# A change to a kernel

A Trainium2 kernel in raw Bass. Each change is traced through the code before it is run; then its result is given, and at the end why.

## The inputs

From the reference program:

~~~python
kernel_name = 'mk_decoder_preln_d1_seqx_r8_ff6b5f'
~~~

The reference program's inputs, by name, type and shape:

~~~text
x: float32 [2, 512, 128]
ctx_768: float32 [2, 154, 96]
L0_attn_w_qkv: float32 [128, 384]
L0_attn_w_proj: float32 [128, 128]
L0_attn_b_proj: float32 [128]
L0_xattn_norm_g: float32 [128]
L0_xattn_norm_b: float32 [128]
L0_xattn_tnorm_g: float32 [96]
L0_xattn_tnorm_b: float32 [96]
L0_xattn_Wq: float32 [128, 128]
L0_xattn_bq: float32 [128]
L0_xattn_Wk: float32 [96, 128]
L0_xattn_bk: float32 [128]
L0_xattn_Wv: float32 [96, 128]
L0_xattn_bv: float32 [128]
L0_ffn_rw1: float32 [128, 512]
L0_ffn_rb1: float32 [512]
L0_ffn_rw2: float32 [512, 8]
L0_ffn_rb2: float32 [8]
L0_ffn_ew1: float32 [8, 128, 512]
L0_ffn_eb1: float32 [8, 512]
L0_ffn_ew2: float32 [8, 512, 128]
L0_ffn_eb2: float32 [8, 128]
~~~

## The kernel

This version passes the check below. Parts that the changes do not touch are left out, as marked.

~~~python
from contextlib import ExitStack
import concourse.bass as bass
import numpy as np
from concourse import mybir
F32 = mybir.dt.float32
F16 = mybir.dt.float16
BF16 = mybir.dt.bfloat16
I32 = mybir.dt.int32
U32 = mybir.dt.uint32
ALU = mybir.AluOpType
ACT = mybir.ActivationFunctionType
AX = mybir.AxisListType
P = 128
B = 2
L = 512
D = 128
H = 16
DH = D // H
TT = L // P
NT = B * TT
HG = 4
G = H // HG
KC = L // P
NC = 154
CD = 96
NCB = NC - P
CW = P + 32
E = 8
F = 512
M = F // P
CAP = 512
EPS = 1e-5
SCALE = float(DH) ** -0.5
NB = 3
NS = 3
NP = 2
LIMIT = 60.0
SHIFT = 64.0
WUP = 64.0
HUP = 4.0
FILL_0 = (1, 1, 2, 2, 2, 2, 1, 1, 1, 1, 1, 2, 1, 1, 1, 1, 1)
FILL_1 = (1, 0, 1, 0, 0, 1, 1, 0, 0, 0, 0, 1, 0, 1, 0, 0, 1, 0, 0, 1, 0, 0, 0, 1, 0, 0, 0, 1, 0, 1, 1, 1, 1, 0, 0, 0, 1, 1, 1)
FILL_2 = (2, 2, 2, 2, 2, 2, 2, 2, 1, 1, 1, 1, 1, 1, 1, 1, 1, 1, 1, 1, 1, 1, 1, 1, 1, 1, 1, 1, 2, 2, 2, 2, 2, 2, 2, 2, 2, 2, 4, 4)
VROWS = 42
def weave(main, filler, per):
    out = []
    for step in main:
        out.append(step)
        for _ in range(per):
            if filler:
                out.append(filler.pop(0))
    return out
def blend(main, filler, counts):
    out = []
    filler = list(filler)
    for i, step in enumerate(main):
        out.append(step)
        for _ in range(counts[i] if i < len(counts) else 0):
            if filler:
                out.append(filler.pop(0))
    return out + filler
def schedule():
    def attention(b):
        units = [(g, c) for g in range(G) for c in range(KC)]
        out = []
        for i, (g, c) in enumerate(units):
            out.append([("scores1", b, g, c)])
            if i > 0:
                out[-1].append(("values1", b, *units[i - 1]))
            if c == 0 and g > 0:
                out[-1].append(("out1", b, g - 1))
            if c == 1 and g > 0:
                out[-1].append(("heads1", b, g - 1))
            if i % 2 == 0:
                out[-1].append(("round", (b * len(units) + i) // 2))
            elif b * len(units) + i > 1:
                out[-1].append(("remainder", (b * len(units) + i) // 2 - 1))
        if b == B - 1:
            out[-1].append(("remainder", 2 * E - 1))
        return out + [[("values1", b, *units[-1]), ("out1", b, G - 1)], [("heads1", b, G - 1)]]
    def after_attention(b):
        return [("joined", b), ("project", b), ("norm2", b), ("root", b), ("scale2", b), ("turn2", b),
                ("query2", b), ("sizes", b + B)] + [("spread2", b, g) for g in range(G)] + \
               [("flag", b + B), ("guard", b + B)]
    def cross(b):
        out = []
        for g in range(G + 1):
            if g < G:
                out.append(("scores2", b, g))
            if g > 0:
                out += [("values2", b, g - 1), ("out2", b, g - 1)]
            if g > 1:
                out.append(("heads2", b, g - 2))
        return out + [("heads2", b, G - 1)]
    def router(b):
        return [("norm3", b), ("root", b), ("scale3", b), ("turn3", b)] + [("router_hidden", b, m) for m in range(M)] + \
               [("logits", b), ("places", b), ("gates", b), ("bias_out", b)]
    def experts(b):
        hidden = [("hidden", b, *divmod(k, M)) for k in range(E * M)]
        outs = [("expert_out", b, *divmod(k, TT)) for k in range(E * TT)]
        out = [("split3", b)]
        for k in range(E * M + 5):
            if k < E * M:
                out.append(hidden[k])
            if k >= 5:
                out.append(outs[k - 5])
        return out
    def flat(groups):
        return [s for g in groups for s in g]
    plan = [("norm1", 0), ("root", 0), ("scale1", 0), ("turn1", 0), ("qkv", 0), ("sizes", 0)] + \
           [("spread1", 0, g) for g in range(G)] + [("flag", 0), ("guard", 0)]
    early = [("norm1", 1), ("root", 1), ("scale1", 1), ("vectors",), ("turn1", 1), ("ctx_norm",),
             ("qkv", 1), ("ctx_root",), ("ctx_scale",), ("ctx_turn",), ("ctx_keys",), ("sizes", 1)] + \
            [("ctx_spread", g) for g in range(G)] + [("ctx_values",)] + \
            [("spread1", 1, g) for g in range(G)] + [("flag", 1), ("guard", 1)]
    plan += flat(blend(attention(0), [[s] for s in early], FILL_0))
    chain = after_attention(0) + cross(0) + router(0)
    plan += flat(blend([[s] for s in chain], attention(1), FILL_1))
    chain = after_attention(1) + cross(1) + router(1)
    plan += blend(chain, experts(0), FILL_2)
    plan += experts(1)
    return plan
BANKS = {
    "vectors": ["vecT"], "turn1": ["xT"], "qkv": ["q", "k", "v"], "spread1": ["sq", "sk"], "sizes": ["size"],
    "flag": ["flag"], "ctx_turn": ["cT"], "ctx_keys": ["k2"], "ctx_spread": ["sk2"],
    "ctx_values": ["v2a", "v2b"],
    "heads1": ["oT"], "joined": ["aT"], "project": ["proj"], "turn2": ["x2T"], "query2": ["q2"], "spread2": ["sq2"],
    "heads2": ["oT2"], "turn3": ["x3T"], "router_hidden": ["r"], "logits": ["lg"],
    "places": ["pos"], "gates": ["gT"], "bias_out": ["b2"], "hidden": ["h"],
}
def build(nc, x, ctx_in, w_qkv, w_proj, wq, rw1, rw2, ew1, ew2, eb2, wkv, vectors, rows, c_bias, c_full, c_half,
          out):
    plan = schedule()
# ... lines 134 to 151 left out
            normed_after[({"scale1": "xT", "scale2": "x2T", "scale3": "x3T"}[step[0]], step[1])] = normed_tiles
# ... lines 153 to 173 left out
    with ExitStack() as stack:
        def sb(name, shape, dt=F32):
            return stack.enter_context(nc.sbuf_tensor(name, shape, dt))
        def sem(name):
            return stack.enter_context(nc.semaphore(name))
# ... lines 179 to 187 left out
        ew2hi_s = sb("ew2hi_s", [P, E, F], F16)
        ew2lo_s = sb("ew2lo_s", [P, E, F], F16)
# ... lines 190 to 194 left out
        bias_s = sb("bias_s", [P, KC, L])
# ... lines 196 to 216 left out
        max_s = sb("max_s", [P, TT, H])
        maxhi_s = sb("maxhi_s", [H, L], F16)
        maxlo_s = sb("maxlo_s", [H, L], F16)
        q16_s = sb("q16_s", [P, B, G, L], F16)
        k16_s = sb("k16_s", [P, B, G, L], F16)
        kz_s = sb("kz_s", [P, 2, HG, L], F16)
        v_s = sb("v_s", [P, B, KC, H, 32])
        prob_s = sb("prob_s", [P, NP, HG, L])
        prob2_s = sb("prob2_s", [P, NP, HG, L])
        probb_s = sb("probb_s", [P, 2, L])
        o_s = sb("o_s", [P, 2, L])
        o2_s = sb("o2_s", [P, 2, L])
        rden_s = sb("rden_s", [P, 2, B * G, TT, HG])
        att_s = xn_s[:, :, :].rearrange("p (b t) d -> p b t d", b=B)
# ... lines 231 to 247 left out
        gatey_s = sb("gatey_s", [P, NT, E])
        gate2_s = sb("gate2_s", [P, NT, 2, E])
        keep_s = sb("keep_s", [P, NT, E])
        gateT_s = sb("gateT_s", [E, B, L])
        rT_s = prob2_s[:, 0, :, :]
        both_s = sb("both_s", [P, 4, M, L], F16)
        hhi_s, hlo_s = both_s[:, 0:2, :, :], both_s[:, 2:4, :, :]
        raw_s = both_s[:, 0:4, :, :].rearrange("p s m l -> p (s m l)").bitcast(F32).rearrange("p (s w) -> p s w", w=F)
        free_s = prob_s[:, :, :, :].rearrange("p s j l -> p (s j) l")
        h_s = free_s[:, 0:2, :]
        x3_s = free_s[:, 2:6, :].rearrange("p s l -> p (s l)").bitcast(F16).rearrange("p (b s l) -> p b s l", b=B, s=4)
        x3hi_s, x3lo_s = x3_s[:, :, 0, :], x3_s[:, :, 1, :]
        bank = [stack.enter_context(nc.psum_tensor(f"bank{i}", [P, 512], F32)) for i in range(NB)]
        sbank = [stack.enter_context(nc.psum_tensor(f"sbank{i}", [P, 512], F32)) for i in range(NS)]
        obank = stack.enter_context(nc.psum_tensor("obank", [P, 512], F32))
        obank2 = stack.enter_context(nc.psum_tensor("obank2", [P, 512], F32))
        in_x = sem("in_x")
        in_first = sem("in_first")
        in_attn = sem("in_attn")
        in_ctx = sem("in_ctx")
        in_cross = sem("in_cross")
# ... lines 269 to 276 left out
        y_full = sem("y_full")
        y_moved = sem("y_moved")
# ... lines 279 to 285 left out
        slot_used = sem("slot_used")
# ... lines 287 to 316 left out
        def bank_of(key):
            return bank[use[key] % NB]
        def take(pe, key):
            n = use[key]
            if n >= NB:
                pe.wait_ge(moved[n % NB], n // NB)
            return bank[n % NB]
        def filled(key):
            return full[use[key] % NB]
        def wait_full(eng, key):
            n = use[key]
            eng.wait_ge(full[n % NB], n // NB + 1)
            return bank[n % NB]
        def emptied(key):
            return moved[use[key] % NB]
        def wait_moved(eng, key):
            n = use[key]
            eng.wait_ge(moved[n % NB], n // NB + 1)
        def bias_pair(eng, arg, pair, done):
            slot = slot_no[arg]
            n = score_no[(*arg, 2 * pair + 1)]
            eng.wait_ge(s_moved[(n - 1) % NS], (n - 1) // NS + 1)
            eng.wait_ge(s_moved[n % NS], n // NS + 1)
            pr = prob_s[:, slot % NP, 2 * pair:2 * pair + 2, :]
            eng.tensor_tensor(pr, pr, bias_s[:, arg[2]:arg[2] + 1, :].to_broadcast([P, 2, L]), ALU.mult).then_inc(done, 1)
        def y_bank(b, e):
            return obank2 if b == 1 and e % 2 == 1 else obank
        def tiles(b):
            return slice(b * TT, (b + 1) * TT)
        def too_large(eng, call):
            wait_moved(eng, ("flag", call))
            return eng.value_load(flag_s[0:1, call:call + 1], min_val=0, max_val=64)
        def operands(call):
            b = call % B
            if call < B:
                return lambda r, g: q16_s[r, b, g, :], lambda r, g: k16_s[r, b, g, :], L
            return lambda r, g: q16_s[r, b, g, :], lambda r, g: k2_s[r, g, b, 0:NC], NC
        block = stack.enter_context(nc.Block())
        @block.sync
        def _(sp):
            sp.dma_start(x_s[:, 0:TT, :], x[0].rearrange("(t p) d -> p t d", p=P)).then_inc(in_x, 16)
            sp.dma_start(wqkv_s[:, :], w_qkv).then_inc(in_first, 16)
            sp.dma_start(half_s[:, :], c_half).then_inc(in_first, 16)
            sp.dma_start(x_s[:, TT:NT, :], x[1].rearrange("(t p) d -> p t d", p=P)).then_inc(in_x, 16)
            sp.dma_start(bias_s[:, :, :], c_bias).then_inc(in_attn, 16)
            sp.dma_start(vec_s[:, :], vectors).then_inc(in_ctx, 16)
            sp.dma_start(ctx_s[:, :, 0, :], ctx_in[:, 0:P, :].rearrange("b k c -> k b c")).then_inc(in_ctx, 16)
            sp.dma_start(ctx_s[0:NCB, :, 1, :], ctx_in[:, P:NC, :].rearrange("b k c -> k b c")).then_inc(in_ctx, 16)
            sp.dma_start(rows_s[:, :], rows.partition_broadcast(P)).then_inc(in_cross, 16)
            sp.dma_start(wkv_s[:, :], wkv).then_inc(in_cross, 16)
            sp.dma_start(wproj_s[:, :], w_proj).then_inc(in_cross, 16)
            sp.dma_start(wq_s[:, :], wq).then_inc(in_cross, 16)
            sp.dma_start(rw1_s[:, :], rw1).then_inc(in_router, 16)
            sp.dma_start(rw2_s[:, :, :], rw2.rearrange("(m p) e -> p m e", p=P)).then_inc(in_router, 16)
            sp.dma_start(eb2_s[:, :], eb2).then_inc(in_router, 16)
            def load_weights(k):
                e, second = divmod(k, 2)
                if k >= 4:
                    sp.wait_ge(weights_done, k - 3)
                if second:
                    sp.dma_start(raw_s[:, k % 4, :].rearrange("p (m c) -> p m c", m=M),
                                 ew2[e].rearrange("(m p) c -> p m c", p=P)).then_inc(in_raw[k % 4], 16)
                else:
                    sp.dma_start(raw_s[:, k % 4, :], ew1[e]).then_inc(in_raw[k % 4], 16)
            for k in range(4):
                load_weights(k)
            def place_keys(n):
                b, g = divmod(n, G)
                wait_moved(sp, ("sk", b, g))
                if n >= 2:
                    last = score_no[(*divmod(n - 2, G), KC - 1, HG - 1)]
                    sp.wait_ge(s_full[last % NS], last // NS + 1)
                for j in range(HG):
                    r = slice(32 * j, 32 * j + 32)
                    sp.dma_start(kz_s[r, n % 2, j, :], k16_s[r, b, g, :]).then_inc(kz_ready[n % 2], 16)
            sp.wait_ge(kz_zero, 1)
            for step in plan:
                if step[0] == "spread1" and step[1:] == (0, 0):
                    place_keys(0)
                if step[0] == "scores1" and step[3] == 0 and step[1:3] != (B - 1, G - 1):
                    place_keys(step[1] * G + step[2] + 1)
                if step[0] == "remainder" and step[1] + 4 < 2 * E:
                    load_weights(step[1] + 4)
                if step[0] == "guard":
                    call = step[1]
                    with sp.If(too_large(sp, call) > 0):
                        sp.wait_ge(halves[call], 2)
                        for part, half in enumerate((maxhi_s, maxlo_s)):
                            for g in range(G):
                                for j in range(HG):
                                    p = 32 * j + 3 * DH + part
                                    sp.dma_start(q16_s[p:p + 1, call % B, g, :],
                                                 half[HG * g + j:HG * g + j + 1, :]).then_inc(shifted[call], 16)
                if step[0] != "expert_out" or step[2:] != (E - 1, TT - 1):
                    continue
                b = step[1]
                sp.wait_ge(y_moved, (b + 1) * E)
                sp.dma_start(out[b].rearrange("(t p) d -> p t d", p=P), x1_s[:, tiles(b), :]).then_inc(stored, 16)
            sp.wait_ge(stored, 16 * B)
        @block.gpsimd
        def _(pool):
            pool.memset(kz_s[:, :, :, :], 0.0).then_inc(kz_zero, 1)
            pool.memset(ones_s[:, :], 1.0).then_inc(ones_done, 1)
            pool.memset(v_s[:, :, :, :, DH:32], 0.0).then_inc(zeroed, 1)
            pool.memset(v2a_s[:, :, :, DH:32], 0.0).then_inc(zeroed, 1)
            pool.memset(v2b_s[:, :, :, DH:32], 0.0).then_inc(zeroed, 1)
            pool.memset(mv_s[:, NT:NT + 4, :], 1.0).then_inc(pads, 1)
            pool.memset(ctxT4_s[:, :, :, :], 0.0).then_inc(pads, 1)
            pool.memset(ctxT_s[:, :, :], 0.0).then_inc(pads, 1)
            pool.memset(k2hi_s[:, :, :], 0.0).then_inc(pads, 1)
            pool.memset(k2lo_s[:, :, :], 0.0).then_inc(pads, 1)
            pool.wait_ge(zeroed, 3)
            pool.memset(v_s[:, :, :, :, DH:DH + 1], 1.0).then_inc(zeroed, 1)
            pool.memset(v2a_s[:, :, :, DH:DH + 1], 1.0).then_inc(zeroed, 1)
            pool.memset(v2b_s[:, :, :, DH:DH + 1], 1.0).then_inc(zeroed, 1)
            pool.wait_ge(in_x, 32)
            pool.wait_ge(in_cross, 16 * 4)
            def add_bias(b):
                pool.wait_ge(xn_done, normed_after[("xT", b)])
                for t in range(b * TT, (b + 1) * TT):
                    pool.tensor_tensor(x_s[:, t, :], x_s[:, t, :], bproj_s, ALU.add).then_inc(xb_done, 1)
            add_bias(0)
            for step in plan:
                if step[0] == "round":
                    k, = step[1:]
                    pool.wait_ge(in_raw[k % 4], 16 * (k // 4 + 1))
                    pool.tensor_scalar((ew1hi_s, ew2hi_s)[k % 2][:, k // 2, :], raw_s[:, k % 4, :], WUP, None,
                                       ALU.mult).then_inc(weights_hi, 1)
                if step[0] == "scores1" and slot_no[step[1:]] % 2 == 1:
                    slot = slot_no[step[1:]]
                    if slot == 1:
                        pool.wait_ge(in_attn, 16)
                    bias_pair(pool, step[1:], 1, biased_by_pool)
                if step == ("turn1", 1):
                    add_bias(1)
        @block.scalar
        def _(act):
            act.dma_start(full_s[:, :], c_full).then_inc(in_first, 16)
            act.preload_act_table_set("natural_log_exp_and_others")
            COL = {"eb1": 0, "rb1": E * M, "norm_g": E * M + M, "norm_b": E * M + M + 1,
                   "bq": E * M + M + 2, "bk": E * M + M + 3}
            def column(name, i=0):
                return col_s[:, COL[name] + i:COL[name] + i + 1]
            def move(key, dst, src, func=ACT.Copy, **kw):
                wait_full(act, key)
                act.activation(dst, src, func, **kw).then_inc(emptied(key), 1)
            roots = 0
            def root(ts):
                act.wait_ge(var_done, roots + 1)
                act.activation(rstd_s[:, ts, 1], rstd_s[:, ts, 0], ACT.Ln).then_inc(root_done, 1)
                act.wait_ge(root_done, 2 * roots + 1)
                act.activation(rstd_s[:, ts, 2], rstd_s[:, ts, 1], ACT.Exp, scale=-0.5).then_inc(root_done, 1)
                return roots + 1
            for step in plan:
# ... lines 471 to 489 left out
                elif stage == "qkv":
                    b, = arg
                    for key, hi in (("q", qhi_s), ("k", khi_s)):
                        ps = wait_full(act, (key, b))
                        act.activation(hi[:, b, :], ps[:, :], ACT.Copy).then_inc(hi_done, 1)
                    ps = bank_of(("v", b))
                    act.wait_ge(zeroed, 4)
# ... lines 497 to 509 left out
                    move(("sk2", g), k2_s[:, g, :, :],
                         bank_of(("sk2", g))[:, 0:B * CW].rearrange("p (b k) -> p b k", b=B),
                         ACT.Identity, bias=shift_s[:, 0:1])
                elif stage == "scores1":
                    b, g, c = arg
                    slot = slot_no[arg]
                    if slot >= NP:
                        act.wait_ge(slot_used, slot - NP + 1)
                    for j in range(HG):
                        n = score_no[(*arg, j)]
                        act.wait_ge(s_full[n % NS], n // NS + 1)
                        act.activation(prob_s[:, slot % NP, j, :], sbank[n % NS][:, :], ACT.Exp,
                                       scale=SCALE).then_inc(s_moved[n % NS], 1)
                elif stage == "scores2":
                    slot = slot2_no[arg]
                    if arg[0] > 0 and arg[1] == 0:
                        wait_full(act, ("lg", arg[0] - 1))
                    if slot >= NP:
                        act.wait_ge(slot2_used, slot - NP + 1)
                    for j in range(HG + 1):
                        n = score_no[(*arg, "x", j)]
                        act.wait_ge(s_full[n % NS], n // NS + 1)
                        dst = prob2_s[:, slot % NP, j, :] if j < HG else probb_s[:, slot % 2, :]
                        act.activation(dst, sbank[n % NS][:, :], ACT.Exp,
                                       scale=SCALE).then_inc(s_moved[n % NS], 1)
                elif stage == "out1":
                    b, g = arg
                    n = group_no[arg]
                    act.wait_ge(slot_used, slot_no[(b, g, KC - 1)] + 1)
                    if n >= 2:
                        wait_full(act, ("oT", *divmod(n - 2, G)))
# ... lines 541 to 563 left out
                elif stage == "places":
                    b, = arg
                    act.wait_ge(route_done, b + 1)
                    act.activation(pr_s[:, tiles(b), 1], pr_s[:, tiles(b), 0], ACT.Exp).then_inc(exp_done, 1)
                elif stage == "gates":
                    b, = arg
                    move(("gT", b), gateT_s[:, b, :], bank_of(("gT", b))[0:E, :])
                elif stage == "split3":
                    b, = arg
                    wait_moved(act, ("x3T", b))
                    act.wait_ge(slot_used, B * G * KC)
                    act.activation(x3hi_s[:, b, :], xT_s[:, b * L:(b + 1) * L], ACT.Copy).then_inc(x3_hi, 1)
                elif stage == "hidden":
                    b, e, m = arg
                    i = b * E + e
                    if m == 0:
                        if i < 2:
                            act.wait_ge(weights_done, 2 * E)
                        else:
                            act.wait_ge(y_full, i - 1)
                    k = i * M + m
                    if k >= 2:
                        act.wait_ge(h_split, k - 1)
                    ps = wait_full(act, ("h", b, e, m))
                    kw = dict(bias=column("eb1", e * M + m), scale=HUP / WUP)
                    act.activation(hhi_s[:, i % 2, m, :], ps[:, :], ACT.Relu, **kw)
                    act.activation(h_s[:, k % 2, :], ps[:, :], ACT.Relu, **kw).then_inc(emptied(("h", b, e, m)), 1)
        @block.vector
        def _(dve):
            counts = {"stats": 0, "aggr": 0, "rstd": 0, "root": 0, "hi": 0, "pick": 0, "gate": 0}
            def mean_var(src, rows, where):
                for i, s in enumerate(src):
                    dve.bn_stats(stats_s[0:rows[i], where + i, :], s).then_inc(stats_done, 1)
                counts["stats"] += len(src)
                dve.wait_ge(stats_done, counts["stats"])
                for i in range(len(src)):
                    dve.bn_aggr(mv_s[0:rows[i], where + i, :], stats_s[0:rows[i], where + i, :]).then_inc(aggr_done, 1)
                counts["aggr"] += len(src)
                dve.wait_ge(aggr_done, counts["aggr"])
            def step_rstd(ins):
                ins.then_inc(rstd_done, 1)
                counts["rstd"] += 1
                dve.wait_ge(rstd_done, counts["rstd"])
            def variance(ts, mul, add):
                dve.tensor_scalar(rstd_s[:, ts, 0], mv_s[:, ts, 1], mul, add, ALU.mult, ALU.add).then_inc(var_done, 1)
            def refine(ts):
                counts["root"] += 1
                dve.wait_ge(root_done, 2 * counts["root"])
                r = rstd_s[:, ts, 2]
                step_rstd(dve.tensor_tensor(rstd_s[:, ts, 1], r, r, ALU.mult))
                step_rstd(dve.scalar_tensor_tensor(out=rstd_s[:, ts, 3], in0=rstd_s[:, ts, 1], scalar=-0.5,
                                                   in1=rstd_s[:, ts, 0], op0=ALU.mult, op1=ALU.mult))
                step_rstd(dve.scalar_tensor_tensor(out=r, in0=rstd_s[:, ts, 3], scalar=1.5, in1=r,
                                                   op0=ALU.add, op1=ALU.mult))
            def measure(b, src, mul=1.0, add=EPS):
                ts = tiles(b)
                mean_var([src[:, t, :] for t in range(ts.start, ts.stop)], [P] * TT, ts.start)
                variance(ts, mul, add)
            def normalise(b, src):
                ts = tiles(b)
                refine(ts)
                for t in range(ts.start, ts.stop):
                    dve.tensor_scalar(xn_s[:, t, :], src[:, t, :], mv_s[:, t, 0:1], rstd_s[:, t, 2:3],
                                      ALU.subtract, ALU.mult).then_inc(xn_done, 1)
            def heads(key, kind, den, n, b, g):
                ps = wait_full(dve, (key, b, g))[:, :].rearrange("p (t j r) -> p t j r", t=TT, j=HG)
                dve.reciprocal(rden_s[:, kind, n, :, :], ps[:, :, :, DH]).then_inc(den, 1)
                dve.wait_ge(den, n + 1)
                dst = att_s[:, b, :, g * 32:(g + 1) * 32].rearrange("p t (j d) -> p t j d", j=HG)
                dve.tensor_tensor(dst, ps[:, :, :, 0:DH], rden_s[:, kind, n, :, :].unsqueeze(3).to_broadcast([P, TT, HG, DH]),
                                  ALU.mult).then_inc(emptied((key, b, g)), 1)
            def pick_step(ins):
                ins.then_inc(pick_done, 1)
                counts["pick"] += 1
                dve.wait_ge(pick_done, counts["pick"])
            def gate_step(ins):
                ins.then_inc(gate_done, 1)
                counts["gate"] += 1
                dve.wait_ge(gate_done, counts["gate"])
            for step in plan:
# ... lines 644 to 652 left out
                elif stage == "qkv":
                    b, = arg
                    for key, hi, lo in (("q", qhi_s, qlo_s), ("k", khi_s, klo_s)):
                        counts["hi"] += 1
                        dve.wait_ge(hi_done, counts["hi"])
                        dve.tensor_tensor(lo[:, b, :], bank_of((key, b))[:, :], hi[:, b, :],
                                          ALU.subtract).then_inc(emptied((key, b)), 1)
# ... lines 660 to 676 left out
                elif stage == "flag":
                    call, = arg
                    ps = wait_full(dve, ("flag", call))
                    dve.tensor_copy(flag_s[0:1, call:call + 1], ps[0:1, 0:1]).then_inc(emptied(("flag", call)), 1)
                elif stage == "guard":
                    call, = arg
# ... lines 683 to 722 left out
                elif stage == "ctx_keys":
                    counts["hi"] += 1
                    dve.wait_ge(hi_done, counts["hi"])
                    bkc = E * M + M + 3
                    ps = bank_of(("k2",))[:, 0:B * CW].rearrange("p (b k) -> p b k", b=B)[:, :, 0:NC]
# ... lines 728 to 740 left out
                elif stage == "scores1":
                    b, g, c = arg
                    slot = slot_no[arg]
                    if slot == 0:
                        dve.wait_ge(in_attn, 16)
                    for pair in range(2 if slot % 2 == 0 else 1):
                        bias_pair(dve, arg, pair, biased)
# ... lines 748 to 782 left out
                elif stage == "query2":
                    b, = arg
                    gc = E * M + M
                    counts["hi"] += 1
                    dve.wait_ge(hi_done, counts["hi"])
                    dve.scalar_tensor_tensor(out=qlo_s[:, b, :], in0=bank_of(("q2", b))[:, :],
                                             scalar=col_s[:, gc + 2:gc + 3], in1=qhi_s[:, b, :], op0=ALU.add,
# ... lines 790 to 815 left out
                elif stage == "places":
# ... lines 817 to 828 left out
                    dve.tensor_scalar(keep_s[:, ts, :], ps[:, 0:TT * E].rearrange("p (t e) -> p t e", t=TT), float(CAP),
                                      None, ALU.is_lt).then_inc(emptied(("pos", b)), 1)
                    wait_moved(dve, ("pos", b))
                    dve.scalar_tensor_tensor(out=gatey_s[:, ts, :], in0=gate2_s[:, ts, 0, :], scalar=1.0 / (WUP * HUP),
                                             in1=keep_s[:, ts, :], op0=ALU.mult, op1=ALU.mult)
                    gate_step(dve.tensor_tensor(gate_s[:, ts, :], gate2_s[:, ts, 0, :], keep_s[:, ts, :], ALU.mult))
                elif stage == "bias_out":
                    b, = arg
                    ps = wait_full(dve, ("b2", b))
                    dve.tensor_tensor(x1_s[:, tiles(b), :], ps[:, :].rearrange("p (t d) -> p t d", t=TT),
                                      x1_s[:, tiles(b), :], ALU.add).then_inc(emptied(("b2", b)), 1)
                elif stage == "split3":
                    b, = arg
                    dve.wait_ge(x3_hi, b + 1)
                    dve.tensor_tensor(x3lo_s[:, b, :], xT_s[:, b * L:(b + 1) * L], x3hi_s[:, b, :],
                                      ALU.subtract).then_inc(x3_split, 1)
                elif stage == "hidden":
                    b, e, m = arg
                    i = b * E + e
                    wait_moved(dve, ("h", b, e, m))
                    dve.tensor_tensor(hlo_s[:, i % 2, m, :], h_s[:, (i * M + m) % 2, :], hhi_s[:, i % 2, m, :],
                                      ALU.subtract).then_inc(h_split, 1)
                elif stage == "expert_out" and arg[2] == TT - 1:
                    b, e, t = arg
                    if e == 0:
                        wait_moved(dve, ("b2", b))
                    else:
                        dve.wait_ge(y_moved, b * E + e)
                    dve.wait_ge(y_full, b * E + e + 1)
                    ps = y_bank(b, e)
                    for t in range(TT):
                        ins = dve.scalar_tensor_tensor(out=x1_s[:, b * TT + t, :], in0=ps[:, t * D:(t + 1) * D],
                                                       scalar=gatey_s[:, b * TT + t, e:e + 1],
                                                       in1=x1_s[:, b * TT + t, :], op0=ALU.mult, op1=ALU.add)
                    ins.then_inc(y_moved, 1)
        @block.tensor
        def _(pe):
            counts = {"xn": 0, "gate": 0, "pick": 0}
            def transposes(key, src, n=TT, rows=P):
                ps = take(pe, key)
                for t in range(n):
                    ins = pe.transpose(ps[0:rows, t * P:(t + 1) * P], src(t), ident_s)
                ins.then_inc(filled(key), 1)
            def normed(key, b):
                pe.wait_ge(xn_done, normed_after[key])
                transposes(key, lambda t: xn_s[:, b * TT + t, :])
            def spread(key, hi, lo, side, g):
                ps = take(pe, key)
                r = slice(32 * g, 32 * g + 32)
                n = hi.free_size()
                pe.matmul(ps[:, 0:n], spread_s[r, 2 * side, :], hi, start=True, stop=False)
                pe.matmul(ps[:, 0:n], spread_s[r, 2 * side + 1, :], lo, start=False, stop=True).then_inc(filled(key), 1)
            def next_scores(n):
                if n >= NS:
                    pe.wait_ge(s_moved[n % NS], n // NS)
                return sbank[n % NS]
            for step in plan:
# ... lines 886 to 922 left out
                elif stage == "flag":
# ... lines 924 to 927 left out
                    pe.matmul(ps[0:1, 0:1], large_s[:, call:call + 1], ones_s[:, :], start=True,
                              stop=True).then_inc(filled(("flag", call)), 1)
                elif stage == "guard":
                    call, = arg
                    queries, keys, n = operands(call)
                    with pe.If(too_large(pe, call) > 0):
# ... lines 934 to 937 left out
                        for g in range(G):
                            wait_moved(pe, (("sq" if call < B else "sq2"), call % B, g))
                            wait_moved(pe, ("sk", call % B, g) if call < B else ("sk2", g))
                        for i in range(H * TT):
                            h, t = divmod(i, TT)
# ... lines 943 to 976 left out
                elif stage == "scores1":
# ... lines 978 to 980 left out
                    for j in range(HG):
                        n = score_no[(*arg, j)]
                        ps = next_scores(n)
                        pe.matmul(ps[:, :], kz_s[:, (b * G + g) % 2, j, c * P:(c + 1) * P], q16_s[:, b, g, :],
                                  start=True, stop=True).then_inc(s_full[n % NS], 1)
                elif stage == "values1":
                    b, g, c = arg
                    if c == 0:
                        wait_moved(pe, ("v", b))
                        n = group_no[(b, g)]
                        if n > 0:
                            pe.wait_ge(o_moved, n)
                    slot = slot_no[arg]
                    for j in range(HG):
                        if j == 2 and slot % 2 == 1:
                            pe.wait_ge(biased_by_pool, slot // 2 + 1)
                        elif j % 2 == 0:
                            pe.wait_ge(biased, slot // 2 * 3 + slot % 2 * 2 + j // 2 + 1)
                        ins = pe.matmul(obank[32 * j:32 * j + 32, :], v_s[:, b, c, HG * g + j, :],
                                        prob_s[:, slot % NP, j, :], start=(c == 0), stop=(c == KC - 1))
                    ins.then_inc(slot_used, 1)
                elif stage == "scores2":
                    b, g = arg
                    wait_moved(pe, ("sq2", b, g))
                    for j in range(HG):
                        n = score_no[(*arg, "x", j)]
                        r = slice(32 * j, 32 * j + 32)
                        ps = next_scores(n)
                        pe.matmul(ps[:, :], k2_s[r, g, b, 0:P], q16_s[r, b, g, :], start=True,
                                  stop=True).then_inc(s_full[n % NS], 1)
                    n = score_no[(*arg, "x", HG)]
                    ps = next_scores(n)
                    for j in range(HG):
                        r = slice(32 * j, 32 * j + 32)
                        ins = pe.matmul(ps[r, :], k2_s[r, g, b, P:CW], q16_s[r, b, g, :], start=True, stop=True)
                    ins.then_inc(s_full[n % NS], 1)
                elif stage == "values2":
                    b, g = arg
# ... lines 1019 to 1024 left out
                    for j in range(HG):
                        n = score_no[(*arg, "x", j)]
                        pe.wait_ge(s_moved[n % NS], n // NS + 1)
                        pe.matmul(obank2[32 * j:32 * j + 32, :], v2a_s[:, b, HG * g + j, :],
                                  prob2_s[:, slot % NP, j, :], start=True, stop=False)
                    n = score_no[(*arg, "x", HG)]
                    pe.wait_ge(s_moved[n % NS], n // NS + 1)
                    for j in range(HG):
                        r = slice(32 * j, 32 * j + NCB)
# ... lines 1034 to 1097 left out
                elif stage == "bias_out":
# ... lines 1099 to 1101 left out
                    for t in range(TT):
                        ins = pe.matmul(ps[:, t * D:(t + 1) * D], gateT_s[:, b, t * P:(t + 1) * P], eb2_s[:, :],
                                        start=True, stop=True)
                    ins.then_inc(filled(("b2", b)), 1)
                elif stage == "hidden":
                    b, e, m = arg
# ... lines 1108 to 1116 left out
                elif stage == "expert_out":
                    b, e, t = arg
                    i = b * E + e
                    if t == 0:
# ... lines 1121 to 1123 left out
                        elif b == 1 and e == 1:
                            pe.wait_ge(o2_moved, B * G)
                        else:
                            pe.wait_ge(y_moved, i if b == 0 or e == 0 else i - 1)
                    ps = y_bank(b, e)
                    r = slice(t * P, (t + 1) * P)
                    for m in range(M):
                        c = slice(m * D, (m + 1) * D)
                        pairs = ((hhi_s, ew2hi_s), (hhi_s, ew2lo_s), (hlo_s, ew2hi_s))
                        for n, (h, w) in enumerate(pairs):
                            ins = pe.matmul(ps[:, r], h[:, i % 2, m, r], w[:, e, c], start=(m == 0 and n == 0),
                                            stop=(m == M - 1 and n == 2))
                    if t == TT - 1:
                        ins.then_inc(y_full, 1)
                elif stage == "heads1":
                    n = group_no[arg]
                    pe.wait_ge(o_moved, n + 1)
# ... lines 1141 to 1145 left out
def constants():
# ... lines 1147 to 1161 left out
    iota = np.tile(np.arange(E, dtype=np.float32), (P, 1))
# ... lines 1163 to 1167 left out
def kernel(x, ctx_768, L0_attn_w_qkv, L0_attn_w_proj, L0_attn_b_proj, L0_xattn_norm_g, L0_xattn_norm_b,
# ... lines 1169 to 1175 left out
    vectors = np.concatenate([np.asarray(v) for v in (
        L0_ffn_eb1.reshape(-1), L0_ffn_rb1, L0_xattn_norm_g, L0_xattn_norm_b, L0_xattn_bq, L0_xattn_bk,
        L0_xattn_tnorm_g, fill, L0_xattn_tnorm_b, fill)]).reshape(VROWS, P)
# ... lines 1179 to 1185 left out
    for name, a in given.items():
        a = np.ascontiguousarray(a)
        arrays[name] = a
        args[name] = nc.dram_tensor(name, a.shape, mybir.dt.from_np(a.dtype), kind="ExternalInput").ap()
    out = nc.dram_tensor("out", (B, L, D), F32, kind="ExternalOutput").ap()
# ... lines 1191 to 1194 left out
~~~

## The check

Each version is built for the chip and then run in the instruction-level simulator with its race detector on. The run must end, and the outputs must be finite and agree with the reference within bounds. A version can fail by a data race, a semaphore race, a deadlock, NaN or inf, wrong values, a read of memory that it has not written, or a refusal by the build. The simulator fills memory that was never written with NaN and refuses most reads of bytes that still belong to an earlier tile.

## Change 1, to the kernel above

~~~diff
--- before.py
+++ after.py
@@ -38,9 +38,10 @@
 SHIFT = 64.0
 WUP = 64.0
 HUP = 4.0
-FILL_0 = (1, 1, 2, 2, 2, 2, 1, 1, 1, 1, 1, 2, 1, 1, 1, 1, 1)
+FILL_0 = (1, 1, 1, 1, 1, 1, 1, 1, 1, 1, 1, 1, 1, 1, 1, 1, 1)
 FILL_1 = (1, 0, 1, 0, 0, 1, 1, 0, 0, 0, 0, 1, 0, 1, 0, 0, 1, 0, 0, 1, 0, 0, 0, 1, 0, 0, 0, 1, 0, 1, 1, 1, 1, 0, 0, 0, 1, 1, 1)
-FILL_2 = (2, 2, 2, 2, 2, 2, 2, 2, 1, 1, 1, 1, 1, 1, 1, 1, 1, 1, 1, 1, 1, 1, 1, 1, 1, 1, 1, 1, 2, 2, 2, 2, 2, 2, 2, 2, 2, 2, 4, 4)
+FILL_2 = (2, 2, 3, 2, 2, 2, 2, 2, 2, 1, 1, 1, 1, 1, 1, 1, 1, 1, 1, 1, 1, 1, 1, 1, 1, 1, 1, 1, 1, 1, 1, 1, 1, 1, 1, 3, 3, 4)
+FILL_3 = (2, 2, 2, 2, 3, 3, 3, 2)
 VROWS = 42
 def weave(main, filler, per):
     out = []
@@ -58,7 +59,7 @@
         for _ in range(counts[i] if i < len(counts) else 0):
             if filler:
                 out.append(filler.pop(0))
-    return out + filler
+    return out, filler
 def schedule():
     def attention(b):
         units = [(g, c) for g in range(G) for c in range(KC)]
@@ -91,9 +92,9 @@
                 out += [("values2", b, g - 1), ("out2", b, g - 1)]
             if g > 1:
                 out.append(("heads2", b, g - 2))
-        return out + [("heads2", b, G - 1)]
+        return out + [("heads2", b, G - 1), ("norm3", b), ("root", b), ("scale3", b), ("turn3", b)]
     def router(b):
-        return [("norm3", b), ("root", b), ("scale3", b), ("turn3", b)] + [("router_hidden", b, m) for m in range(M)] + \
+        return [("router_hidden", b, m) for m in range(M)] + \
                [("logits", b), ("places", b), ("gates", b), ("bias_out", b)]
     def experts(b):
         hidden = [("hidden", b, *divmod(k, M)) for k in range(E * M)]
@@ -107,18 +108,17 @@
         return out
     def flat(groups):
         return [s for g in groups for s in g]
-    plan = [("norm1", 0), ("root", 0), ("scale1", 0), ("turn1", 0), ("qkv", 0), ("sizes", 0)] + \
-           [("spread1", 0, g) for g in range(G)] + [("flag", 0), ("guard", 0)]
-    early = [("norm1", 1), ("root", 1), ("scale1", 1), ("vectors",), ("turn1", 1), ("ctx_norm",),
-             ("qkv", 1), ("ctx_root",), ("ctx_scale",), ("ctx_turn",), ("ctx_keys",), ("sizes", 1)] + \
-            [("ctx_spread", g) for g in range(G)] + [("ctx_values",)] + \
-            [("spread1", 1, g) for g in range(G)] + [("flag", 1), ("guard", 1)]
-    plan += flat(blend(attention(0), [[s] for s in early], FILL_0))
-    chain = after_attention(0) + cross(0) + router(0)
-    plan += flat(blend([[s] for s in chain], attention(1), FILL_1))
-    chain = after_attention(1) + cross(1) + router(1)
-    plan += blend(chain, experts(0), FILL_2)
-    plan += experts(1)
+    plan = [("norm1", 0), ("root", 0), ("scale1", 0), ("norm1", 1), ("turn1", 0), ("root", 1), ("qkv", 0),
+            ("ctx_norm",), ("ctx_root",), ("scale1", 1), ("spread1", 0, 0), ("spread1", 0, 1), ("sizes", 0),
+            ("spread1", 0, 2), ("vectors",), ("turn1", 1), ("spread1", 0, 3), ("flag", 0), ("ctx_scale",), ("guard", 0)]
+    early = [("qkv", 1), ("ctx_turn",), ("sizes", 1), ("ctx_keys",)] + [("ctx_spread", g) for g in range(G)] + \
+            [("ctx_values",)] + [("spread1", 1, g) for g in range(G)] + [("flag", 1), ("guard", 1)]
+    plan += flat(sum(blend(attention(0), [[s] for s in early], FILL_0), []))
+    chain = after_attention(0) + cross(0) + router(0)[0:M]
+    plan += flat(sum(blend([[s] for s in chain], attention(1), FILL_1), []))
+    steps, left = blend(router(0)[M:] + after_attention(1) + cross(1), experts(0), FILL_2)
+    plan += steps
+    plan += sum(blend(router(1), left + experts(1), FILL_3), [])
     return plan
 BANKS = {
     "vectors": ["vecT"], "turn1": ["xT"], "qkv": ["q", "k", "v"], "spread1": ["sq", "sk"], "sizes": ["size"],
@@ -358,12 +358,12 @@
             sp.dma_start(wqkv_s[:, :], w_qkv).then_inc(in_first, 16)
             sp.dma_start(half_s[:, :], c_half).then_inc(in_first, 16)
             sp.dma_start(x_s[:, TT:NT, :], x[1].rearrange("(t p) d -> p t d", p=P)).then_inc(in_x, 16)
-            sp.dma_start(bias_s[:, :, :], c_bias).then_inc(in_attn, 16)
             sp.dma_start(vec_s[:, :], vectors).then_inc(in_ctx, 16)
             sp.dma_start(ctx_s[:, :, 0, :], ctx_in[:, 0:P, :].rearrange("b k c -> k b c")).then_inc(in_ctx, 16)
             sp.dma_start(ctx_s[0:NCB, :, 1, :], ctx_in[:, P:NC, :].rearrange("b k c -> k b c")).then_inc(in_ctx, 16)
             sp.dma_start(rows_s[:, :], rows.partition_broadcast(P)).then_inc(in_cross, 16)
             sp.dma_start(wkv_s[:, :], wkv).then_inc(in_cross, 16)
+            sp.dma_start(bias_s[:, :, :], c_bias).then_inc(in_attn, 16)
             sp.dma_start(wproj_s[:, :], w_proj).then_inc(in_cross, 16)
             sp.dma_start(wq_s[:, :], wq).then_inc(in_cross, 16)
             sp.dma_start(rw1_s[:, :], rw1).then_inc(in_router, 16)
@@ -411,6 +411,7 @@
                     continue
                 b = step[1]
                 sp.wait_ge(y_moved, (b + 1) * E)
+                wait_moved(sp, ("b2", b))
                 sp.dma_start(out[b].rearrange("(t p) d -> p t d", p=P), x1_s[:, tiles(b), :]).then_inc(stored, 16)
             sp.wait_ge(stored, 16 * B)
         @block.gpsimd
@@ -632,6 +633,12 @@
                 dst = att_s[:, b, :, g * 32:(g + 1) * 32].rearrange("p t (j d) -> p t j d", j=HG)
                 dve.tensor_tensor(dst, ps[:, :, :, 0:DH], rden_s[:, kind, n, :, :].unsqueeze(3).to_broadcast([P, TT, HG, DH]),
                                   ALU.mult).then_inc(emptied((key, b, g)), 1)
+            added = None
+            def wait_added():
+                if added and added[0] == "b2":
+                    wait_moved(dve, added)
+                elif added:
+                    dve.wait_ge(y_moved, added[1] * E + added[2] + 1)
             def pick_step(ins):
                 ins.then_inc(pick_done, 1)
                 counts["pick"] += 1
@@ -835,6 +842,8 @@
                 elif stage == "bias_out":
                     b, = arg
                     ps = wait_full(dve, ("b2", b))
+                    wait_added()
+                    added = ("b2", b)
                     dve.tensor_tensor(x1_s[:, tiles(b), :], ps[:, :].rearrange("p (t d) -> p t d", t=TT),
                                       x1_s[:, tiles(b), :], ALU.add).then_inc(emptied(("b2", b)), 1)
                 elif stage == "split3":
@@ -850,10 +859,8 @@
                                       ALU.subtract).then_inc(h_split, 1)
                 elif stage == "expert_out" and arg[2] == TT - 1:
                     b, e, t = arg
-                    if e == 0:
-                        wait_moved(dve, ("b2", b))
-                    else:
-                        dve.wait_ge(y_moved, b * E + e)
+                    wait_added()
+                    added = ("y", b, e)
                     dve.wait_ge(y_full, b * E + e + 1)
                     ps = y_bank(b, e)
                     for t in range(TT):
~~~

### Trace

1. The diff, hunk by hunk.
 - FILL_0 and FILL_2 change, FILL_3 is new: only the place of steps in the plan.
 - `blend` returns `out, filler` instead of their sum.
 - `cross(b)` ends with norm3, root, scale3, turn3; `router(b)` loses these four.
 - The prologue is rewritten: norm1/scale1 of batch 1, ctx_norm, ctx_root, vectors, turn1 1 and ctx_scale move before guard 0. This touches x_s, xn_s, rstd_s, mv_s, var_done, root_done and the `bank` rotation.
 - The later plan starts experts(0) at logits 0 and spreads the left-over over router(1). It touches sbank, obank, obank2, h, y_full, y_moved.
 - The bias_s DMA moves later on the SP queue (in_attn).
 - SP waits for b2 before it stores out.
 - DVE gets `added` and `wait_added` for x1_s.

2. `blend` callers. `sum(blend(...), [])` gives `out + filler`, the old value; `flat` then opens the groups. The FILL_2 call unpacks `steps, left`. All callers fit the new return, so this closes.

3. Prologue and semaphores. DVE runs norm1 0, scale1 0, norm1 1, ctx_norm, scale1 1, ctx_scale; ACT runs root 0, root 1, ctx_root. Could `refine` meet the wrong root? It waits `root_done, 2 * counts["root"]`: 2, 4, 6, in the order batch 0, batch 1, ctx, which is also ACT's order. When ACT runs ahead to 6, the wait for 4 is still met by increments in that same order, and the rows of rstd_s are distinct in `tiles(b)`. Parts of ctx_norm and ctx_scale are left out. On the printed lines this closes.

4. The keys. At scores1 (0,3,0) SP calls place_keys(4), which waits for sk (1,0). In `early`, spread1 (1,0) is entry 9, placed after unit 9, ahead of unit 12 = (3,0). No wait runs backwards there. The moved bias_s DMA still counts to 16 alone on in_attn, which DVE waits for at slot 0 and Pool at slot 1.

5. `wait_added`. `added` is a local of the DVE function, read by the closure at call time. After bias_out 0 it is ("b2", 0), so expert_out (0,0,3) waits for b2 moved. Later it holds ("y", b, e), which waits y_moved >= b*E+e+1, the increment of that very step. SP's b2 wait is a plain >= on `moved`. Each update of x1_s is ordered; this closes.

6. Waits that look forward in the plan. In ACT's hidden at m == 0 with i >= 2 the line is `act.wait_ge(y_full, i - 1)`. y_full is raised by PE at expert_out with t = 3. The hidden step k = 4i waits for output index 4(i-2)+3 = 4i-5. In `experts`, output k-5 directly follows hidden k, so ACT waits for the filler step just after its own. Alone this is harmless: PE's hidden does not need ACT's. Is it still harmless when `blend` puts a chain step between the two?

7. Filler positions: f0 is split3, f1 to f5 are hidden 0..4, then hidden k at f = 2k-4 and, up to j = 26, output j at f = 2j+7. The critical pairs (hidden 4i, output 4i-5) sit at f = 8i-4 and 8i-3: 12/13, 20/21, 28/29, 36/37, 44/45, 52/53.

8. Chain positions. `router(0)[M:]` gives 0 to 3 (logits, places, gates, bias_out). after_attention(1) has 14 steps, 4 to 17. cross(1) begins at 18: scores2 (1,0) is 18, scores2 (1,1) is 19, values2 (1,0) is 20, out2 (1,0) is 21. FILL_2 starts 2, 2, 3, then six 2s, then 1s from index 9. Fillers emitted after chain 0..9: 2, 4, 7, 9, 11, 13, 15, 17, 19, 20; from there the count is 11 + index. After chain 17 it is 28, after 18 it is 29, after 19 it is 30.

9. The first pairs. Pair 12/13 is split by chain 6, norm2, a step without PE work. Pair 20/21 is split by chain 11, sizes; its PE and DVE lines are left out, so nothing rests on it.

10. Pair 28/29: f28 is emitted after chain 18 and f29 after chain 19. The plan therefore reads scores2 (1,0); hidden (0,4,0); scores2 (1,1); expert_out (0,2,3). Check: k = 16 is e = 4, m = 0; output 11 is e = 2, t = 3.

11. ACT at hidden (0,4,0): i = 4, so it waits y_full >= 3. The third increment comes from expert_out (0,2,3). ACT will not reach its part of scores2 (1,1) before that; the Trainium skill's PSUM page describes the ScalarE queue as strict FIFO.

12. PE: hidden (0,4,0) is issued, then scores2 (1,1). That step takes five score banks: four in `for j in range(HG)` plus `score_no[(*arg, "x", HG)]`. NS = 3, and `next_scores` does `pe.wait_ge(s_moved[n % NS], n // NS)`, that is, score n-3 must be moved. For the first three takes the scores waited for are the last three of scores2 (1,0), which ACT moved before hidden (0,4,0). The fourth take needs the first score of (1,1) moved. Only ACT raises s_moved in the printed steps, for this score in its own scores2 (1,1).

13. So PE stands at the fourth score waiting for ACT; ACT stands at hidden (0,4,0) waiting for expert_out (0,2,3), which PE issues after scores2 (1,1). Can PE reorder out of it? Per the Trainium skill's TensorE page only LDWEIGHTS is pulled ahead; matmuls stay in program order, and the wait sits in PE's own stream. Does another engine raise y_full? The only printed increment is in PE's expert_out. The cycle stands.

14. In the earlier plan FILL_2 gave a cumulative 9 + index over old chain steps from 7 on, so pair 28/29 was split by old chain 21, heads2 (1,0). No five-score step lay inside that pair, which agrees with the passing kernel.

15. Remaining pairs: 36/37 is split by chain 27, values2 (1,2), whose scores ACT moved at chain 26 before hidden 20. 44/45 is split by chain 35, a root without PE work. 52/53 both follow chain 37. These close. obank and obank2 reuse is guarded by the o_moved, y_moved and o2_moved waits.

16. Weighing: nothing in steps 2 to 5 yields a race on the printed lines. The cycle of steps 10 to 13 follows from plan order and holds on every schedule. The forecast is a hang in the middle of cross(1), before any output is stored.

Verdict before the run: it deadlocks (chance of passing: 4 in 100).

### Result

The version deadlocked.

~~~text
DeadlockException: Deadlock detected!
simulate(): machine quiescent with 9 timeline(s) still parked — deadlock:
  Core 0: PE waits for ACT, ACT waits for PE.
  The program has branches, so an instruction said to be still to come may never run.
  Core 0: PE is stuck at I-4280 (EventSemaphore, just before kernel.py:927): squared (Sem135) is 6 and must be >= 8. ACT I-984 (Activation, kernel.py:479) would add 1, but comes 3 instructions after I-980, where ACT is stuck; 1 more instruction would add to it.
  Core 0: ACT is stuck at I-980 (EventSemaphore, just before kernel.py:590): y_full (Sem116) is 1 and must be >= 2. PE I-4294 (Matmult, kernel.py:1141) would add 1, but comes 14 instructions after I-4280, where PE is stuck; 14 more instructions would add to it.
  Core 0: SP is stuck at I-285 (TensorLoad, kernel.py:348): bank_moved2 (Sem123) is 28 and must be >= 31. ACT I-987 (Activation, kernel.py:463) would add 1, but comes 5 instructions after I-980, where ACT is stuck; 22 more instructions would add to it.
  Core 0: PL is stuck at I-5635 (EventSemaphore, just after kernel.py:341): barrier_Pool_Activation_PE_DVE_SP_gather (Sem96) is 0 and must be >= 4. ACT I-5626 (Drain, just after kernel.py:591) would add 1, but comes 206 instructions after I-980, where ACT is stuck; 3 more instructions would add to it.
  Core 0: DVE
~~~

## Trying a fix

PE lacks `squared` 8, which ACT adds three instructions past I-980. ACT lacks `y_full` 2, which PE adds 14 past I-4280. ACT's value is `i - 1` with i = 3: `hidden` (0,3,0). Its partner, `expert_out` (0,1,3), is filler 21. The new FILL_2 puts filler 20 after chain 10, query2, and filler 21 after chain 11, sizes. PE's left-out wait is likely in sizes, the split that step 9 passed over. SP, Pool and, as far as the cut message shows, the others follow. The pair at scores2 (1,1), steps 10 to 13, has the same slip, not yet reached. Repair must put every awaited output before its hidden step. Swapping the two appends in `experts` does this for all pairs; tuning FILL_2 would mend them singly.

~~~diff
--- before.py
+++ after.py
@@ -102,8 +102,8 @@
         out = [("split3", b)]
         for k in range(E * M + 5):
+            if k >= 5:
+                out.append(outs[k - 5])
             if k < E * M:
                 out.append(hidden[k])
-            if k >= 5:
-                out.append(outs[k - 5])
         return out
     def flat(groups):
~~~

Output 4i-5 now precedes hidden 4i, so ACT's `y_full` wait points backward wherever `blend` cuts. The first output of an expert still follows that expert's four hidden steps and one more. Fillers keep their count; the `bank` rotation is renumbered from the plan, and the buffer waits are unchanged. The remaining risk is a race or another forward wait in left-out lines, perhaps in the new prologue or router overlap, that this deadlock hid. A pass is likely. Chance of passing: 82 in 100.

The patched version passed the check.

The pass fits the reversed order: each awaited output now precedes its hidden step. The patch cures the fault (not run on a chip) and keeps FILL_2; fillers 8i-4 and 8i-3 swap places. Retuning FILL_2 was the other place. "and one more" is false for the last expert: output 28 comes after hidden 31, the last one. "Repair must put every awaited output before its hidden step" is too strict: the kernel before the change passed with the hidden step first. The increment three instructions past I-980 brings `squared` only to 7; one more instruction makes it 8. PE's wait and ACT's increment of `squared` are in left-out lines; the message gives them. That the wait is in sizes is inferred: sizes is the only chain step between fillers 20 and 21, and the message's line 927 falls in the left-out lines just before `flag`. No hunk was tested alone.

## Why change 1 failed

Rule, from plan order: each engine runs its parts of the steps in that order, so a wait met only by a later step is safe only while nothing that the incrementing engine must pass before the increment needs, directly or through another engine, work that the waiting engine does after its wait. A wait for work done before it is harmless, as at pair 36/37. Before the change, guard split this pair instead of sizes. A chip would hang too: both waits are in the program, ScalarE's queue is strict FIFO and matmuls stay in program order, by the Trainium skill's TensorE page.

The trace in hindsight. The right mechanism was found, but on a later pair. Steps 6 to 8 decide it. Step 9 named the actual pair, 20/21 split by sizes, and left it because its lines are left out; "nothing rests on it" is false, since the run stopped there. Step 16's "a hang in the middle of cross(1)" is false: it stops at chain step 11, before cross(1) begins at 18. Step 15's "whose scores ACT moved at chain 26" is false: scores2 (1,2) is chain 22; 26 is scores2 (1,3); its closing stands. The scores2 cycle of steps 10 to 13 recounts correctly, but the run stopped before reaching it. The patched version lacks it: expert_out (0,2,3) is now filler 28, ahead of scores2 (1,1), and hidden (0,4,0) is filler 29.

To carry over. When a change re-interleaves two step lists, list each wait in one list that is met by a later step of the same list, and check that no step placed between them makes the incrementing engine wait, directly or through another engine, for work that the waiting one does only after its wait. Follow a pair split by an unprinted step as an open risk.
